# A change to a kernel

A Trainium2 kernel in raw Bass. Each change is traced through the code before it is run; then its result is given, and at the end why.

## The inputs

From the reference program:

~~~python
kernel_name = 'mk_vit_tower_d2_tok_img768_r4_1c9512'
~~~

The reference program's inputs, by name, type and shape:

~~~text
x: float32 [16, 3, 96, 96]
L0_tok_W_proj: float32 [192, 768]
L0_tok_b_proj: float32 [192]
L0_attn_gamma: float32 [192]
L0_attn_beta: float32 [192]
L0_attn_w_qkv: float32 [192, 2304]
L0_attn_w_out: float32 [768, 192]
L0_attn_b_out: float32 [192]
L0_ffn_w_in: float32 [1024, 192]
L0_ffn_g_in: float32 [192]
L0_ffn_w_out: float32 [192, 512]
L0_ffn_g_out: float32 [512]
L1_attn_qkv_weight: float32 [576, 192]
L1_attn_q_bias: float32 [192]
L1_attn_v_bias: float32 [192]
L1_attn_proj_weight: float32 [192, 192]
L1_attn_proj_bias: float32 [192]
L1_attn_ttt_lr_weight: float32 [12, 1, 192]
L1_attn_ttt_lr_bias: float32 [12, 1]
L1_attn_ttt_norm_weight: float32 [12, 16]
L1_attn_ttt_norm_bias: float32 [12, 16]
L1_attn_W1: float32 [12, 16, 16]
L1_attn_b1: float32 [12, 1, 16]
L1_ffn_gate_w: float32 [8, 192]
L1_ffn_w13: float32 [8, 1024, 192]
L1_ffn_w2: float32 [8, 192, 512]
L1_ffn_norm_w: float32 [8, 192]
~~~

## The kernel

This version passes the check below. Parts that the changes do not touch are left out, as marked.

~~~python
import math
from contextlib import ExitStack
import numpy as np
import concourse.bass as bass
from concourse import mybir
F32, BF16, F16, U32 = mybir.dt.float32, mybir.dt.bfloat16, mybir.dt.float16, mybir.dt.uint32
ALU, ACT, AX = mybir.AluOpType, mybir.ActivationFunctionType, mybir.AxisListType
B, NP, D = 16, 36, 192
T = B * NP
CPP = 768
KC = CPP // 128
NT = -(-T // 128)
HF = D // 2
AH, AD = 12, 64
HP = AH // 2
PAIRS = B // 2
FH = 512
TH, TD = 12, 16
G3 = 3
TT = -(-B // G3)
# ... lines 21 to 26 stand in the diff
_at = 0
for _name, _n in [("vb", D), ("b_proj", D), ("lrb", TH), ("b_out", D), ("g_in", D), ("g_out", FH), ("pb", D),
                  ("tg", D), ("tb", D), ("b1", D)]:
    ROWS[_name] = (_at, _n)
    _at += _n
NROW = _at
def rows_of(i):
    return min(128, T - 128 * i)
def tower(nc, d, out):
    ctx = ExitStack()
    with ctx:
# ... lines 38 to 42 left out
        v_scr = nc.dram_tensor("v_scratch", (T, AH * 2 * AD), F16).ap()
        V_W, K_W, WQKV_W = B * HP * 128, HP * B * 72, 2 * 3 * AH * AD
        arenaV = sb("arena_v", [128, V_W])
        arenaK = sb("arena_k", [128, K_W + WQKV_W])
        Vbd = arenaV[0:72, :].bitcast(F16).rearrange("p (b h y c x) -> p b h y c x", b=B, h=HP, y=2, x=2)
        Kbd = arenaK[:, 0:K_W].bitcast(F16).rearrange("p (x h b c) -> p x h b c", x=2, h=HP, b=B)
        wqkv = arenaK[0:HF, K_W:].bitcast(F16).rearrange("p (x j n) -> p x j n", x=2, j=2)
# ... lines 50 to 61 left out
        arena = sb("arena_2", [128, A2W])
# ... lines 63 to 79 left out
        aoT = xpT
        x16 = carve([0], 2, 2, T, rows=HF, dt=F16)
        v_sb = carve(at, NT, AH, AD, 2, dt=F16)
        qT = carve(at, 2, HP, T + 64 - NP, dt=F16)
        woT = carve(at, 2, HP, D, dt=F16)
        P = carve(at, 3, 432)
        P16 = carve(at, 2, 2, 432, dt=F16)
        PT = carve(at, 2, 2, 768, rows=72, dt=F16)
# ... lines 88 to 160 left out
        tri, ones16 = sb("tri", [128, 128], F16), sb("ones16", [128, 128], F16)
        iota = sb("iota", [128, CAP], F16)
        iota8 = sb("iota8", [128, E])
        slot = sb("slot", [SH, 2])
        bmask = sb("bmask", [TR, G3])
        hsel = sb("hsel", [HF, 2, TH], F16)
# ... lines 167 to 173 stand in the diff
        wkn = sb("wkn", [HF, 2, D])
        w1s = sb("w1s", [HF, 2, TD])
        bdw1 = sb("bdw1", [HF + 1, 2, HF])
        wpj = sb("wpj", [HF, 2, D])
        gateT = sb("gateT", [HF, 2, E])
        st, mv = sb("st", [128, NT, 6]), sb("mv", [128, NT, 2])
        arg, rs, half_ = sb("arg", [128, 2 * NT]), sb("rs", [128, 2 * NT]), sb("mhalf", [128, 2 * NT])
        mx, sm, ri = sb("mx", [128, 2, AH]), sb("sm", [128, 2, AH]), sb("ri", [128, 2, AH])
        am, c1, qs = sb("am", [128, NT]), sb("c1", [128, NT]), sb("qs", [128, NT])
        am2, c2, ssq = sb("am2", [128, NT]), sb("c2", [128, NT]), sb("ssq", [128, NT])
        wsum, mw, sw, mwd = sb("wsum", [128, 2]), sb("mw", [128, 2]), sb("sw", [128, 2]), sb("mwd", [128, 2])
# ... lines 185 to 189 left out
        wmean = sb("wmean", [HF, 2])
# ... lines 191 to 193 left out
        ones, nmagic = sb("ones", [128, 1]), sb("nmagic", [128, 1])
# ... lines 195 to 204 left out
        zeroed, idb_made = sem("zeroed"), sem("identity_bf16")
        v_stored, vbd_loaded = sem("v_stored"), [sem(f"v_of_pair{p}_loaded") for p in range(PAIRS)]
        exped, rinved, normed, hbias = sem("exped"), sem("rinved"), sem("normed"), sem("hbias")
        x_round, q_ready, yg_done, sq_done, arg2, pow2, y_round, yi_done = (sem(n) for n in (
            "xi_rounded", "xi_quantised", "y_times_g", "ysq_done", "y_arg", "y_pow", "y_rounded", "yi_quantised"))
        wq_part, wq_sum, wq_done = sem("weight_sums"), sem("weights_rounded"), sem("weights_quantised")
# ... lines 211 to 214 left out
        x_hi, x_lo, wv_hi, wv_lo, wqk_hi, wqk_lo, wo_hi, wo_lo = (sem(n) for n in (
            "patch_hi", "patch_lo", "wv_hi", "wv_lo", "wqk_hi", "wqk_lo", "wo_hi", "wo_lo"))
        xn_hi, xn_lo, q_hi, k_hi, v_hi, p_hi, p_lo, ao_hi = (sem(n) for n in (
# ... lines 218 to 232 left out
        def plan(*key, at=None):
            if at is None:
                at = ring[1][ring[0] % len(ring[1])]
                ring[0] += 1
            use[key] = (at, count[at])
            count[at] += 1
        for i in range(NT):
            plan("embed", i)
        for i in range(NT):
            plan("xnT", i)
# ... lines 243 to 265 stand in the diff
            ("gate", i) for i in range(2, NT)]
        for key, i in FFN_ORDER:
            plan(key, i)
            if key == "gate":
                plan("up", i)
        plan("wz")
        for i in range(NT):
            plan("yiT", i)
            plan("down", i)
        for i in range(NT):
            plan("x1T", i)
        for n in range(2):
            for key in ("B", "A"):
                for t in range(3 * n, 3 * n + 3):
                    plan(key, t)
        for j in range(2):
            for n in range(2):
                plan("Q", j, n)
# ... lines 284 to 315 left out
        def claim(eng, *key):
            b, n = use[key]
            if n:
                eng.wait_ge(free[b], n)
            return bank[b]
        def wait_full(eng, *key):
            b, n = use[key]
            eng.wait_ge(full[b], n + 1)
            return bank[b]
        def wait_evac(eng, *key):
            b, n = use[key]
            eng.wait_ge(free[b], n + 1)
        def fills(ins, *key):
            ins.then_inc(full[use[key][0]], 1)
        def frees(ins, *key):
            ins.then_inc(free[use[key][0]], 1)
# ... lines 332 to 340 left out
            def then(self, ins):
                self.do(ins)
                self.settle()
        def expert_high(pool, e):
            if e == 0:
                wait_full(pool, "PV", PAIRS - 1)
# ... lines 347 to 350 left out
        def negate_high(act, e):
            act.wait_ge(ehi_loaded[e], 32)
            nc.scalar.activation(w13p[e][:, 1], w13p[e][:, 0], ACT.Copy, scale=-1.0).then_inc(negated, 1)
            nc.scalar.activation(w2p[e][:, 1], w2p[e][:, 0], ACT.Copy, scale=-1.0).then_inc(negated, 1)
# ... lines 355 to 360 left out
        def _(sp):
            def load(dst, name, src=None):
                sp.dma_start(dst, d[name] if src is None else src).then_inc(loaded(name), 16)
            for k in range(KC):
                sp.dma_start(xraw[:, k, :], d["xT"][:, k, :]).then_inc(loaded(f"x{k}"), 16)
                sp.dma_start(wpraw[:, k, :], d["wpT"][:, k, :]).then_inc(loaded(f"x{k}"), 16)
# ... lines 367 to 370 left out
            for name, o in (("wv", 2 * AH * AD), ("wk", AH * AD), ("wq", 0)):
                load(wqkvraw[:, :, o:o + AH * AD], name, d["wqkv"][:, :, o:o + AH * AD])
            load(stage13, "w_in")
            load(stage2[:], "w_out2")
# ... lines 375 to 380 left out
            for i in range(NT):
                r = rows_of(i)
                wait_evac(sp, "v", i, 0)
                wait_evac(sp, "v", i, 1)
                sp.dma_start(v_scr[128 * i:128 * i + r, :], v_sb[0:r, i].rearrange("p h c x -> p (h c x)")).then_inc(v_stored, 16)
            sp.wait_ge(v_stored, 16 * NT)
            sp.wait_ge(zeroed, 2)
            src = v_scr.rearrange("(b k) (h y n) -> y k b h n", k=NP, h=HP, y=2)
            for b in range(B):
# ... lines 390 to 396 stand in the diff
                sp.wait_ge(fin, i + 1)
                sp.dma_start(out[128 * i:128 * i + r, :], h[0:r, i, :]).then_inc(stored, 16)
            sp.wait_ge(stored, 16 * NT)
        @block.tensor
        def _(pe):
            mm, tr = nc.tensor.matmul, nc.tensor.transpose
            for i in range(NT):
                claim(pe, "embed", i)
            for k in range(KC):
                pe.wait_ge(x_lo, 2 * k + 2)
                for i in range(NT):
                    r = rows_of(i)
                    for n, (a_, w_) in enumerate(PARTS):
                        ins = mm(at_bank("embed", i)[0:r, 0:D], xpT[:, a_, k, 128 * i:128 * i + r], wp16[:, w_, k, :],
                                 start=k == 0 and n == 0, stop=k == KC - 1 and n == 2)
                    if k == KC - 1:
                        fills(ins, "embed", i)
            pe.wait_ge(loaded("idh"), 16)
            def x_transposed(key, ln, tiles=range(NT)):
                pe.wait_ge(loaded("idf"), 16)
                for i in tiles:
                    r = rows_of(i)
                    bk = claim(pe, key, i)
# ... lines 420 to 422 left out
                    fills(ins, key, i)
            x_transposed("xnT", 0)
            pe.wait_ge(wv_lo, 1)
            for i in range(NT):
                r = rows_of(i)
                pe.wait_ge(xn_lo, i + 1)
                for c in range(2):
                    bk = claim(pe, "v", i, c)
                    for n, (a_, w_) in enumerate(PARTS):
                        for j in range(2):
# ... lines 433 to 459 stand in the diff
                wait_evac(pe, "PV", min(PAIRS - 1, (128 * (i + 1) - 1) // 72))
                bk = claim(pe, "wo", i)
                for hp in range(HP):
                    for n, (a_, w_) in enumerate(PARTS):
# ... lines 464 to 480 stand in the diff
                        pe.wait_ge(ready, p + 1)
# ... lines 482 to 500 stand in the diff
            pe.wait_ge(idb_made, 1)
            def xi_transposed(i):
                r = rows_of(i)
                bk = claim(pe, "xiT", i)
                pe.wait_ge(q_ready, i + 1)
# ... lines 506 to 508 left out
                fills(ins, "xiT", i)
            def gate_up(i):
                r = rows_of(i)
                pe.wait_ge(wq_done, 2)
                wait_evac(pe, "xiT", i)
                for key, o in (("gate", FH), ("up", 0)):
                    bk = claim(pe, key, i)
                    for j in range(2):
                        ins = mm(bk[0:r, :], xiT[:, j, 128 * i:128 * i + r], wiq[:, j, o:o + FH], start=j == 0, stop=j == 1)
                    fills(ins, key, i)
# ... lines 519 to 543 left out
            pe.wait_ge(zeroed, 3)
# ... lines 545 to 732 left out
        def _(dve):
# ... lines 734 to 749 left out
            for k in range(KC):
                dve.wait_ge(x_hi, 2 * k + 2)
                v.tensor_tensor(xpT[:, 1, k, :], xraw[:, k, :], xpT[:, 0, k, :], ALU.subtract).then_inc(x_lo, 1)
                v.tensor_tensor(wp16[:, 1, k, :], wpraw[:, k, :], wp16[:, 0, k, :], ALU.subtract).then_inc(x_lo, 1)
# ... lines 754 to 764 left out
            v.tensor_tensor(wqkv[:, 1, :, 1536:], wqkvraw[:, :, 1536:], wqkv[:, 0, :, 1536:], ALU.subtract).then_inc(wv_lo, 1)
            for i in range(NT):
                r = rows_of(i)
                dve.wait_ge(xn_hi, i + 1)
                v.tensor_tensor(x16[:, 1, :, 128 * i:128 * i + r], xnT[:, :, 128 * i:128 * i + r],
                                x16[:, 0, :, 128 * i:128 * i + r], ALU.subtract).then_inc(xn_lo, 1)
            dve.wait_ge(loaded("w_in"), 16)
            dve.wait_ge(loaded("w_out2"), 16)
            v.tensor_reduce(wsum[0:HF, 0:1], stage13[:, :, :], AX.XY, ALU.add, apply_absolute_value=True).then_inc(wq_part, 1)
            v.tensor_reduce(wsum[:, 1:2], stage2[:, :, :], AX.XY, ALU.add, apply_absolute_value=True).then_inc(wq_part, 1)
            for i in range(NT):
                r = rows_of(i)
                for c in range(2):
                    bk = wait_full(dve, "v", i, c)
                    dve.wait_ge(v_hi, 2 * i + c + 1)
                    frees(v.tensor_tensor(v_sb[0:r, i, 6 * c:6 * c + 6, :, 1], bk[0:r, 0:384].rearrange("p (h c) -> p h c", h=6),
                                          v_sb[0:r, i, 6 * c:6 * c + 6, :, 0], ALU.subtract), "v", i, c)
            dve.wait_ge(loaded("idf"), 16)
            v.tensor_copy(idb[:], idf[:]).then_inc(idb_made, 1)
            bk = wait_full(dve, "wmean")
            st_.do(v.tensor_scalar(mw[:, 0:1], bk[:, 0:1], 1.0 / (2 * FH * D), 1e-5, ALU.mult, ALU.max))
            frees(v.tensor_scalar(mw[:, 1:2], bk[:, 1:2], 1.0 / (FH * D), 1e-5, ALU.mult, ALU.max), "wmean")
            st_.settle()
# ... lines 788 to 818 stand in the diff
                st_.then(v.tensor_reduce(wmean[:, :], w1s[:, :, :], AX.X, ALU.add))
                st_.then(v.tensor_scalar(wmean[:, :], wmean[:, :], 1.0 / TD, None, ALU.mult))
                st_.then(v.tensor_tensor(w1s[:, :, :], w1s[:, :, :], wmean[:, :].unsqueeze(2).broadcast_to([HF, 2, TD]), ALU.subtract))
                for j in range(2):
                    ins = v.tensor_tensor(bdw1[0:HF, j, :].rearrange("p (a b) -> p a b", b=TD),
                                          w1s[:, j, :].unsqueeze(1).broadcast_to([HF, HF // TD, TD]),
# ... lines 825 to 828 left out
                st_.do(v.tensor_tensor(wb[:, :, 0:D], wa[:, :, D:2 * D], wb[:, :, D:2 * D], ALU.subtract))
                st_.do(v.tensor_tensor(gam2[:], row("tg", TR), row("tg", TR), ALU.mult))
                st_.do(v.tensor_tensor(qbt[:], cols[:, 6:8], cols[:, 8:10], ALU.add))
                st_.do(v.tensor_tensor(rowb[:, 0:D], row("tb", TR), row("vb", TR), ALU.subtract))
                st_.do(v.tensor_reduce(b1m[:], row("b1", TR).rearrange("p (a b) -> p a b", b=TD), AX.X, ALU.add))
# ... lines 834 to 839 left out
                st_.then(v.tensor_tensor(b1c[:].rearrange("p (a b) -> p a b", b=TD), row("b1", TR).rearrange("p (a b) -> p a b", b=TD),
                                         b1m[:].unsqueeze(2).broadcast_to([TR, TH, TD]), ALU.subtract))
                st_.do(v.tensor_copy(rowb[:, D:2 * D], b1c[:]))
                v.tensor_copy(bdw1[HF:HF + 1, :, :].rearrange("p j n -> p (j n)"), b1c[HF:HF + 1, :]).then_inc(bdw1_done, 1)
            def residual(i):
                r = rows_of(i)
                bk = wait_full(dve, "wo", i)
                frees(v.tensor_tensor(h[0:r, i, :], bk[0:r, 0:D], h[0:r, i, :], ALU.add), "wo", i)
# ... lines 848 to 860 stand in the diff
                    st_.then(v.tensor_reduce(mx[:, s % 2, :], sv, AX.X, ALU.max))
                    if s >= 3:
# ... lines 863 to 892 stand in the diff
                st_.do(normalise(NT + i + 1, i, last=False))
            residual(4)
            for g0, g1 in ((0, 3), (3, NT)):
                c = slice(g0, g1)
                if g0:
# ... lines 898 to 904 left out
                for i in range(g0, g1):
                    r = rows_of(i)
                    st_.do(v.tensor_reduce(am[0:r, i:i + 1], xc[0:r, i, :], AX.X, ALU.max, apply_absolute_value=True))
                st_.settle()
                st_.then(v.tensor_scalar(am[:, c], am[:, c], 1e-5, None, ALU.max))
                st_.do(v.tensor_scalar(c1[:, c], am[:, c], mwd[:, 0:1], None, ALU.mult))
                st_.then(v.reciprocal(qs[:, c], am[:, c]))
                st_.then(v.tensor_scalar(qs[:, c], qs[:, c], 127.0, None, ALU.mult))
                for i in range(g0, g1):
                    r = rows_of(i)
                    v.tensor_scalar(xc[0:r, i, :], xc[0:r, i, :], qs[0:r, i:i + 1], MAGIC, ALU.mult, ALU.add).then_inc(x_round, 1)
            for s in range(NT + 4):
# ... lines 917 to 925 left out
                if 0 <= s - 2 < NT:
# ... lines 927 to 934 left out
                    v.tensor_scalar(sg[0:r, i % 4, :], sg[0:r, i % 4, :], qs[0:r, i:i + 1], MAGIC, ALU.mult, ALU.add).then_inc(y_round, 1)
# ... lines 936 to 944 left out
                if s == 7:
                    dve.wait_ge(tw_hi, 4)
                    v.tensor_tensor(wb16[:, 1], wb[:, :, :], wb16[:, 0], ALU.subtract).then_inc(tw_lo, 1)
# ... lines 948 to 1013 left out
            def rstd_spread(n):
# ... lines 1015 to 1019 left out
                v.tensor_tensor(e_[:, :, 1, :].rearrange("p t (h c) -> p t h c", c=TD), rb,
                                e_[:, :, 0, :].rearrange("p t (h c) -> p t h c", c=TD), ALU.subtract).then_inc(e_done, 1)
            for n in range(2):
# ... lines 1023 to 1047 left out
                v.tensor_tensor(G16[:, 3 * n:3 * n + 3, 1, :], GG[:, 3 * n:3 * n + 3, :], G16[:, 3 * n:3 * n + 3, 0, :],
                                ALU.subtract).then_inc(tt_glo, 1)
            for t in range(TT + 3):
# ... lines 1051 to 1057 left out
                if 0 <= u < TT:
# ... lines 1059 to 1063 left out
                    v.tensor_tensor(sq16[:, u % 2, 1, :], sqf[:, u % 2, :], sq16[:, u % 2, 0, :], ALU.subtract).then_inc(sq_lo, 1)
# ... lines 1065 to 1104 left out
            for i in range(NT):
                r = rows_of(i)
                v.tensor_scalar(xs[0:r, i, :], h[0:r, i, :], mv[0:r, i, 0:1], rs[0:r, NT + i:NT + i + 1],
                                ALU.subtract, ALU.mult).then_inc(xs_f, 1)
            bk = wait_full(dve, "logits")
            dve.wait_ge(zeroed, 6)
# ... lines 1111 to 1119 left out
            v.tensor_tensor(wts[:, :, 0], top[:, :, 1], top[:, :, 0], ALU.subtract).then_inc(lam, 1)
# ... lines 1121 to 1145 left out
            v.tensor_tensor(cwp[:, :, :, 1], cw[:], cwp[:, :, :, 0], ALU.subtract).then_inc(cw_done, 1)
# ... lines 1147 to 1177 left out
            def z_split(e):
# ... lines 1179 to 1182 left out
                v.tensor_tensor(zp[:, 1], zf[:, :, :], zp[:, 0], ALU.subtract).then_inc(z_done, 1)
                st_.then(v.tensor_tensor(cws[:, e % 2, :], cwx[:, e % 2, :, 0], cwx[:, e % 2, :, 1], ALU.add))
            onehots(0)
            for s in range(E + 1):
# ... lines 1187 to 1193 left out
                if s >= 1:
# ... lines 1195 to 1205 left out
                    v.tensor_tensor(yp[:, 1], yf[:, :, :], yp[:, 0], ALU.subtract).then_inc(yp_done, 1)
                if s < E:
# ... lines 1208 to 1220 left out
                    v.tensor_tensor(actp[:, 1], actf[:, :, :], actp[:, 0], ALU.subtract).then_inc(act_done, 1)
# ... lines 1222 to 1227 left out
        def _(act):
# ... lines 1229 to 1233 left out
            for k in range(KC):
                act.wait_ge(loaded(f"x{k}"), 32)
                a(xpT[:, 0, k, :], xraw[:, k, :], ACT.Copy).then_inc(x_hi, 1)
                a(wp16[:, 0, k, :], wpraw[:, k, :], ACT.Copy).then_inc(x_hi, 1)
            act.wait_ge(loaded("cols"), 16)
            act.wait_ge(loaded("wv"), 16)
            a(wqkv[:, 0, :, 1536:], wqkvraw[:, :, 1536:], ACT.Copy).then_inc(wv_hi, 1)
            act.wait_ge(loaded("wk"), 16)
            a(wqkv[:, 0, :, 768:1536], wqkvraw[:, :, 768:1536], ACT.Copy).then_inc(wqk_hi, 1)
            for i in range(NT):
                r = rows_of(i)
                bk = wait_full(act, "xnT", i)
                for j in range(2):
                    ins = a(xnT[:, j, 128 * i:128 * i + r], bk[0:HF, 128 * j:128 * j + r], ACT.Identity,
                            scale=cols[:, j:j + 1], bias=cols[:, 2 + j:3 + j])
                frees(ins, "xnT", i)
                wait_evac(act, "xnT", i)
                a(x16[:, 0, :, 128 * i:128 * i + r], xnT[:, :, 128 * i:128 * i + r], ACT.Copy).then_inc(xn_hi, 1)
            act.wait_ge(loaded("wq"), 16)
            a(wqkv[:, 0, :, 0:768], wqkvraw[:, :, 0:768], ACT.Copy).then_inc(wqk_hi, 1)
            for i in range(NT):
                r = rows_of(i)
                for c in range(2):
# ... lines 1257 to 1303 stand in the diff
                act.wait_ge(loaded(name), 16)
            a(wa16[:, 0], wa[:, :, :], ACT.Copy).then_inc(tw_hi, 1)
            a(wpj16[:, 0], wpj[:, :, :], ACT.Copy).then_inc(tw_hi, 1)
            def xi_quantised(tiles):
                for i in tiles:
                    r = rows_of(i)
                    act.wait_ge(x_round, i + 1)
                    a(xi[0:r, i, :], xc[0:r, i, :], ACT.Identity, bias=nmagic[0:r, 0:1]).then_inc(q_ready, 1)
                for i in tiles:
                    r = rows_of(i)
                    bk = wait_full(act, "xiT", i)
                    frees(a(xiT[:, :, 128 * i:128 * i + r],
                            bk[0:HF, :].bitcast(BF16)[:, 0:256].rearrange("p (j n) -> p j n", j=2)[:, :, 0:r], ACT.Copy), "xiT", i)
            xi_quantised(range(3))
            for s in range(NT + 3):
# ... lines 1319 to 1337 left out
                if 0 <= s - 2 < NT:
# ... lines 1339 to 1342 left out
                    a(yi[0:r, i % 2, :], sg[0:r, i % 4, :], ACT.Identity, bias=nmagic[0:r, 0:1]).then_inc(yi_done, 1)
                if s == 0:
                    act.wait_ge(bdw1_done, 2)
                    a(base16[:, 0], bdw1[:, :, :], ACT.Copy).then_inc(tw_hi, 1)
                if s == 6:
                    wait_evac(act, "wz")
                    act.wait_ge(loaded("lrT"), 16)
                    a(wb16[:, 0], wb[:, :, :], ACT.Copy).then_inc(tw_hi, 1)
            for i in range(NT):
                r = rows_of(i)
                bk = wait_full(act, "x1T", i)
                a(xnp[:, 0, :, 128 * i:128 * i + r], bk[0:HF, 0:256].rearrange("p (j n) -> p j n", j=2)[:, :, 0:r],
                  ACT.Copy).then_inc(x1_hi, 1)
            def k_high(t):
# ... lines 1357 to 1359 left out
                a(K16[:, t % 3, 0, :], bk[0:TR, 0:D], ACT.Copy).then_inc(k1_hi, 1)
# ... lines 1361 to 1373 left out
            def gradient_high(n):
                act.wait_ge(tt_g, n + 1)
                a(G16[:, 3 * n:3 * n + 3, 0, :], GG[:, 3 * n:3 * n + 3, :], ACT.Copy).then_inc(tt_ghi, 1)
# ... lines 1377 to 1388 left out
            act.wait_ge(zeroed, 5)
            for j in range(2):
                for n in range(2):
                    bk = wait_full(act, "Q", j, n)
                    a(q16[0:HF, 0, j, 288 * n:288 * n + 288], bk[0:HF, 0:288], ACT.Identity, bias=cols[:, 8 + j:9 + j])
                    a(qtb[:, j, 288 * n:288 * n + 288], bk[0:HF, 0:288], ACT.Identity, bias=qbt[:, j:j + 1]).then_inc(q1_hi, 1)
# ... lines 1395 to 1398 left out
            def w_high(t):
# ... lines 1400 to 1403 left out
                a(W16[t % 2][:, 0], Wt[:, t % 2], ACT.Copy).then_inc(w_hi, 1)
            def z_high(u):
                bk = wait_full(act, "Z", u)
                z = bk[0:HF, 0:2 * TR]
                a(zT[:, u], z.rearrange("p (j n) -> p j n", j=2), ACT.Copy).then_inc(z_copied, 1)
# ... lines 1409 to 1439 left out
            for i in range(NT):
                r = rows_of(i)
                act.wait_ge(xs_f, i + 1)
                a(xsp[0:r, 0, i, :], xs[0:r, i, :], ACT.Copy).then_inc(xs_hi, 1)
            act.wait_ge(lam, 1)
            a(wts[:, :, 1], wts[:, :, 0], ACT.Exp).then_inc(ex1, 1)
            table(ACT.Silu)
            negate_high(act, 4)
            for s in range(E):
# ... lines 1449 to 1473 left out
                a(actp[:, 0], actf[:, :, :], ACT.Copy).then_inc(acth, 1)
        @block.gpsimd
        def _(pool):
# ... lines 1477 to 1486 left out
            g.memset(arenaK[:, 0:K_W], 0.0).then_inc(zeroed, 1)
# ... lines 1488 to 1491 left out
            def weight_low(n, w, w16):
                pool.wait_ge(tw_hi, n + 1)
                g.tensor_tensor(w16[:, 1], w[:, :, :], w16[:, 0], ALU.subtract).then_inc(tw_lo, 1)
            for i in range(NT):
                power(ln_arg, i + 1, i, 0, ln_pow)
            for n in range(2):
                pool.wait_ge(wqk_hi, n + 1)
                o = slice(768 - 768 * n, 1536 - 768 * n)
                g.tensor_tensor(wqkv[:, 1, :, o], wqkvraw[:, :, o], wqkv[:, 0, :, o], ALU.subtract).then_inc(wqk_lo, 1)
            pool.wait_ge(wqk_lo, 2)
            pool.wait_ge(wv_lo, 1)
            wait_full(pool, "embed", NT - 1)
            g.memset(arenaV[0:72, :], 0.0).then_inc(zeroed, 1)
# ... lines 1505 to 1508 left out
                ins = g.tensor_tensor(h[0:r, i, :], h[0:r, i, :], row("b_out", r), ALU.add)
                if i < NT - 1:
                    st_.do(ins)
            ins.then_inc(hbias, 1)
            for p in range(PAIRS):
# ... lines 1514 to 1520 stand in the diff
            for i in range(NT):
                power(ln_arg, NT + i + 1, i, 0, ln_pow)
            weight_low(0, wa, wa16)
            weight_low(1, wpj, wpj16)
            for e in range(1, E - 1):
# ... lines 1526 to 1537 left out
            g.memset(xnp[:, :, :, T:], 0.0).then_inc(zeroed, 1)
# ... lines 1539 to 1548 left out
            ins.then_inc(zeroed, 1)
            for t in range(TT):
                wait_evac(pool, "A", t)
                for x, done in enumerate((km_hi, km_lo)):
                    g.tensor_tensor(Km[t][:, x, :, :, 0:HF],
                                    K16[:, t % 3, x, :].rearrange("p (j n) -> p j n", j=2).unsqueeze(1).broadcast_to([TR, G3, 2, HF]),
                                    bmask[:, :].unsqueeze(2).unsqueeze(3).broadcast_to([TR, G3, 2, HF]), ALU.mult).then_inc(done, 1)
                if t == 0:
# ... lines 1557 to 1559 left out
                    g.memset(q16[HF:HF + 1, 0, :, :], 1.0).then_inc(zeroed, 1)
                    pool.wait_ge(zeroed, 5)
                if t == 2:
                    expert_low(pool, 1)
            for t in range(TT):
# ... lines 1565 to 1567 left out
                g.tensor_tensor(W16[t % 2][:, 1], Wt[:, t % 2], W16[t % 2][:, 0], ALU.subtract).then_inc(w_lo, 1)
# ... lines 1569 to 1576 left out
            for i in range(NT):
# ... lines 1578 to 1581 left out
                if i == 1:
                    wait_full(pool, "proj", NT - 1)
                    st_.then(g.memset(lg[:], 0.0))
                    g.memset(posf[:], 0.0).then_inc(zeroed, 1)
# ... lines 1586 to 1607 left out
        "wqkv": tiles(x["L0_attn_w_qkv"], HF),
# ... lines 1609 to 1643 left out
~~~

## The check

Each version is built for the chip and then run in the instruction-level simulator with its race detector on. The run must end, and the outputs must be finite and agree with the reference within bounds. A version can fail by a data race, a semaphore race, a deadlock, NaN or inf, wrong values, a read of memory that it has not written, or a refusal by the build. The simulator fills memory that was never written with NaN and refuses most reads of bytes that still belong to an earlier tile.

## Change 1, to the kernel above

~~~diff
--- before.py
+++ after.py
@@ -21,6 +21,8 @@
 TR = G3 * NP
 E, CAP = 8, int(math.ceil(1.25 * 2 * T / 8))
 SH = CAP // 2
+KCOLS = ((0, T // 2), (T // 2, T))
+QCOLS = ((0, T // 2 + 64 - NP), (T // 2 + 64 - NP, T))
 PARTS = ((0, 0), (0, 1), (1, 0))
 MAGIC = 12582912.0
 ROWS = {}
@@ -167,7 +169,7 @@
         bd = sb("bd", [HF + 1, HF])
         stage_a, stage2 = sb("stage_a", [128, 4 * FH]), sb("stage2", [128, 4, D])
         stage13 = stage_a[0:HF, :].rearrange("p (j n) -> p j n", j=2)
-        woraw = stage_a[:, 0:HP * D].rearrange("p (k n) -> p k n", k=HP)
+        woraw = arenaK[:, K_W:K_W + HP * D].rearrange("p (k n) -> p k n", k=HP)
         wiq, w2q = sb("wiq", [HF, 2, 2 * FH], BF16), sb("w2q", [128, 4, D], BF16)
         wa = sb("wa", [HF, 2, 2 * D])
         wb = sb("wb", [HF, 2, 2 * D + TH])
@@ -243,23 +245,26 @@
         for i in range(NT):
             for c in range(2):
                 plan("v", i, c)
+        plan("wmean")
         for hp in range(HP):
-            if hp == 0:
-                plan("wmean")
-            for n in range(2):
-                plan("k", hp, n)
-            for n in range(2):
-                plan("q", hp, n)
-        for s in range(PAIRS + 3):
-            if s < PAIRS:
-                plan("S", s)
-            if 0 <= s - 2 < PAIRS:
-                plan("PT", s - 2, 0)
-                plan("PT", s - 2, 1)
+            plan("k", hp, 0)
+            plan("q", hp, 0)
+        plan("S", 0)
+        for s in range(PAIRS + 4):
+            if 0 <= s - 4:
+                plan("PV", s - 4)
             if 0 <= s - 3 < PAIRS:
-                plan("PV", s - 3)
+                plan("PT", s - 3, 0)
+                plan("PT", s - 3, 1)
+            if s + 1 < PAIRS:
+                plan("S", s + 1)
+            if s < 3:
+                for hp in (2 * s, 2 * s + 1):
+                    plan("k", hp, 1)
+                    plan("q", hp, 1)
             if s >= PAIRS:
-                plan("wo", s - PAIRS)
+                if s < PAIRS + 3:
+                    plan("wo", s - PAIRS)
         for i in range(3, NT):
             plan("wo", i)
         FFN_ORDER = [("xiT", 0), ("xiT", 1), ("xiT", 2), ("gate", 0), ("gate", 1), ("xiT", 3), ("xiT", 4)] + [
@@ -390,7 +395,7 @@
                 for y_ in range(2):
                     sp.dma_start(Vbd[NP * y_:NP * y_ + NP, b, :, y_].rearrange("p h c x -> p h (c x)"),
                                  src[y_, :, b]).then_inc(vbd_loaded[b // 2], 16)
-            sp.wait_ge(wq_done, 2)
+            wait_full(sp, "q", HP - 1, 1)
             load(woraw, "woT")
             for i in range(NT):
                 r = rows_of(i)
@@ -433,27 +438,23 @@
                             ins = mm(bk[0:r, 0:384], x16[:, a_, j, 128 * i:128 * i + r],
                                      wqkv[:, w_, j, 1536 + 384 * c:1536 + 384 * c + 384], start=n + j == 0, stop=n == 2 and j == 1)
                     fills(ins, "v", i, c)
+            bk = claim(pe, "wmean")
+            pe.wait_ge(wq_part, 2)
+            pe.wait_ge(zeroed, 1)
+            mm(bk[:, 0:1], ones[0:HF, :].broadcast_to([HF, 128]), wsum[0:HF, 0:1], start=True, stop=True)
+            ins = mm(bk[:, 1:2], ones[:, :].broadcast_to([128, 128]), wsum[:, 1:2], start=True, stop=True)
+            fills(ins, "wmean")
+            def keys_queries(hp, n):
+                for key, o, (c0, c1) in (("k", AH * AD, KCOLS[n]), ("q", 0, QCOLS[n])):
+                    bk = claim(pe, key, hp, n)
+                    pe.wait_ge(wqk_lo, 1 if key == "k" else 2)
+                    for m, (a_, w_) in enumerate(PARTS):
+                        for j in range(2):
+                            ins = mm(bk[:, 0:c1 - c0], wqkv[:, w_, j, o + 128 * hp:o + 128 * hp + 128],
+                                     x16[:, a_, j, c0:c1], start=m + j == 0, stop=m == 2 and j == 1)
+                    fills(ins, key, hp, n)
             for hp in range(HP):
-                if hp == 0:
-                    bk = claim(pe, "wmean")
-                    pe.wait_ge(wq_part, 2)
-                    pe.wait_ge(zeroed, 1)
-                    mm(bk[:, 0:1], ones[0:HF, :].broadcast_to([HF, 128]), wsum[0:HF, 0:1], start=True, stop=True)
-                    ins = mm(bk[:, 1:2], ones[:, :].broadcast_to([128, 128]), wsum[:, 1:2], start=True, stop=True)
-                    fills(ins, "wmean")
-                for key, o in (("k", AH * AD), ("q", 0)):
-                    for n in range(2):
-                        bk = claim(pe, key, hp, n)
-                        pe.wait_ge(wqk_lo, 1 if key == "k" else 2)
-                        for m, (a_, w_) in enumerate(PARTS):
-                            for j in range(2):
-                                ins = mm(bk[:, 0:288], wqkv[:, w_, j, o + 128 * hp:o + 128 * hp + 128],
-                                         x16[:, a_, j, 288 * n:288 * n + 288], start=m + j == 0, stop=m == 2 and j == 1)
-                        fills(ins, key, hp, n)
-            for hp in range(HP):
-                for n in range(2):
-                    wait_evac(pe, "k", hp, n)
-                    wait_evac(pe, "q", hp, n)
+                keys_queries(hp, 0)
             def output_projection(i):
                 pe.wait_ge(wo_lo, 1)
                 r = rows_of(i)
@@ -464,17 +465,35 @@
                         ins = mm(bk[0:r, 0:D], aoT[:, a_, hp, 128 * i:128 * i + r], woT[:, w_, hp, :],
                                  start=hp + n == 0, stop=hp == HP - 1 and n == 2)
                 fills(ins, "wo", i)
-            for s in range(PAIRS + 3):
-                if s < PAIRS:
-                    bk = claim(pe, "S", s)
+            def scores(p):
+                if p % 4 == 0:
+                    for hp in range(HP):
+                        wait_evac(pe, "k", hp, p // 4)
+                        wait_evac(pe, "q", hp, p // 4)
+                bk = claim(pe, "S", p)
+                for x in range(2):
+                    b = 2 * p + x
+                    for hp in range(HP):
+                        for n, (a_, w_) in enumerate(PARTS):
+                            ins = mm(bk[64 * x:64 * x + 64, 72 * hp:72 * hp + 72], qT[:, a_, hp, NP * b:NP * b + 64],
+                                     Kbd[:, w_, hp, b, :], start=n == 0, stop=n == 2)
+                fills(ins, "S", p)
+            def values(p):
+                wait_evac(pe, "PT", p, 0)
+                wait_evac(pe, "PT", p, 1)
+                pe.wait_ge(vbd_loaded[p], 16 * 4)
+                bk = claim(pe, "PV", p)
+                for hp in range(HP):
                     for x in range(2):
-                        b = 2 * s + x
-                        for hp in range(HP):
-                            for n, (a_, w_) in enumerate(PARTS):
-                                ins = mm(bk[64 * x:64 * x + 64, 72 * hp:72 * hp + 72], qT[:, a_, hp, NP * b:NP * b + 64],
-                                         Kbd[:, w_, hp, b, :], start=n == 0, stop=n == 2)
-                    fills(ins, "S", s)
-                p = s - 2
+                        for n, (a_, w_) in enumerate(PARTS):
+                            ins = mm(bk[:, 72 * hp + NP * x:72 * hp + NP * x + NP], Vbd[:, 2 * p + x, hp].rearrange("p y c x -> p (y c) x")[:, :, w_],
+                                     PT[:, p % 2, a_, 128 * hp + 64 * x:128 * hp + 64 * x + NP], start=n == 0, stop=n == 2)
+                fills(ins, "PV", p)
+            scores(0)
+            for s in range(PAIRS + 4):
+                if 0 <= s - 4:
+                    values(s - 4)
+                p = s - 3
                 if 0 <= p < PAIRS:
                     for c, ready in enumerate((p_hi, p_lo)):
                         bk = claim(pe, "PT", p, c)
@@ -482,19 +501,12 @@
                         for hp in range(HP):
                             ins = tr(bk[0:72, :].bitcast(F16)[:, 128 * hp:128 * hp + 128], P16[:, p % 2, c, 72 * hp:72 * hp + 72], idh[:])
                         fills(ins, "PT", p, c)
-                p = s - 3
-                if 0 <= p < PAIRS:
-                    wait_evac(pe, "PT", p, 0)
-                    wait_evac(pe, "PT", p, 1)
-                    pe.wait_ge(vbd_loaded[p], 16 * 4)
-                    bk = claim(pe, "PV", p)
-                    for hp in range(HP):
-                        for x in range(2):
-                            for n, (a_, w_) in enumerate(PARTS):
-                                ins = mm(bk[:, 72 * hp + NP * x:72 * hp + NP * x + NP], Vbd[:, 2 * p + x, hp].rearrange("p y c x -> p (y c) x")[:, :, w_],
-                                         PT[:, p % 2, a_, 128 * hp + 64 * x:128 * hp + 64 * x + NP], start=n == 0, stop=n == 2)
-                    fills(ins, "PV", p)
-                if s >= PAIRS:
+                if s + 1 < PAIRS:
+                    scores(s + 1)
+                if s < 3:
+                    for hp in (2 * s, 2 * s + 1):
+                        keys_queries(hp, 1)
+                if PAIRS <= s < PAIRS + 3:
                     output_projection(s - PAIRS)
             for i in range(3, NT):
                 output_projection(i)
@@ -788,31 +800,23 @@
             wait_evac(dve, "wmean")
             st_.do(v.reciprocal(sw[:], mw[:]))
             st_.then(v.tensor_scalar(mwd[:], mw[:], 1.0 / 127.0, None, ALU.mult))
+            def kq_low(hp, n):
+                bk = wait_full(dve, "k", hp, n)
+                dve.wait_ge(k_hi, HP * n + hp + 1)
+                for x in range(2):
+                    o = slice(64 * x, 64 * x + 64)
+                    ins = v.tensor_tensor(Kbd[o, 1, hp, 8 * n:8 * n + 8, NP * x:NP * x + NP],
+                                          bk[o, 0:288].rearrange("p (b k) -> p b k", k=NP),
+                                          Kbd[o, 0, hp, 8 * n:8 * n + 8, NP * x:NP * x + NP], ALU.subtract)
+                frees(ins, "k", hp, n)
+                bk = wait_full(dve, "q", hp, n)
+                dve.wait_ge(q_hi, HP * n + hp + 1)
+                o = slice(*QCOLS[n])
+                frees(v.scalar_tensor_tensor(out=qT[:, 1, hp, o], in0=bk[:, 0:o.stop - o.start], scalar=AD ** -0.5,
+                                             in1=qT[:, 0, hp, o], op0=ALU.mult, op1=ALU.subtract), "q", hp, n)
+            dve.wait_ge(zeroed, 1)
             for hp in range(HP):
-                if hp == 2:
-                    st_.then(v.tensor_scalar(stage2[:], stage2[:], sw[:, 1:2], 1.0, ALU.mult, ALU.min))
-                    v.tensor_scalar(stage2[:], stage2[:], -1.0, MAGIC, ALU.max, ALU.add).then_inc(wq_sum, 1)
-                if hp == 3:
-                    st_.then(v.tensor_scalar(stage13[:], stage13[:], sw[0:HF, 0:1], 1.0, ALU.mult, ALU.min))
-                if hp == 4:
-                    v.tensor_scalar(stage13[:], stage13[:], -1.0, MAGIC, ALU.max, ALU.add).then_inc(wq_sum, 1)
-                for n in range(2):
-                    bk = wait_full(dve, "k", hp, n)
-                    if n == 0:
-                        dve.wait_ge(zeroed, 1)
-                    dve.wait_ge(k_hi, 2 * hp + n + 1)
-                    for x in range(2):
-                        o = slice(64 * x, 64 * x + 64)
-                        ins = v.tensor_tensor(Kbd[o, 1, hp, 8 * n:8 * n + 8, NP * x:NP * x + NP],
-                                              bk[o, 0:288].rearrange("p (b k) -> p b k", k=NP),
-                                              Kbd[o, 0, hp, 8 * n:8 * n + 8, NP * x:NP * x + NP], ALU.subtract)
-                    frees(ins, "k", hp, n)
-                for n in range(2):
-                    bk = wait_full(dve, "q", hp, n)
-                    dve.wait_ge(q_hi, 2 * hp + n + 1)
-                    o = slice(288 * n, 288 * n + 288)
-                    frees(v.scalar_tensor_tensor(out=qT[:, 1, hp, o], in0=bk[:, 0:288], scalar=AD ** -0.5,
-                                                 in1=qT[:, 0, hp, o], op0=ALU.mult, op1=ALU.subtract), "q", hp, n)
+                kq_low(hp, 0)
             def ttt_weights():
                 for name in ("w1s", "bd", "wvT", "wa", "bmask"):
                     dve.wait_ge(loaded(name), 16)
@@ -848,13 +852,14 @@
                 wait_evac(dve, "wo", i)
                 stats(i, 1.0 + 1e-6, 1e-11)
             dve.wait_ge(hbias, 1)
-            for s in range(PAIRS + 3):
-                p = s - 2
+            for s in range(PAIRS + 4):
+                p = s - 1
                 if 0 <= p < PAIRS:
+                    dve.wait_ge(exped, p + 1)
+                    st_.then(v.tensor_reduce(sm[:, p % 2, :], P[:, p % 3, :].rearrange("p (h k) -> p h k", k=NP), AX.X, ALU.add))
                     if p >= 2:
-                        wait_full(dve, "PT", p - 2, 1)
-                    dve.wait_ge(p_hi, p + 1)
-                    v.tensor_tensor(P16[:, p % 2, 1, :], P[:, p % 3, :], P16[:, p % 2, 0, :], ALU.subtract).then_inc(p_lo, 1)
+                        dve.wait_ge(normed, p - 1)
+                    v.reciprocal(ri[:, p % 2, :], sm[:, p % 2, :]).then_inc(rinved, 1)
                 if s < PAIRS:
                     bk = wait_full(dve, "S", s)
                     sv = bk[:, 0:432].rearrange("p (h k) -> p h k", k=NP)
@@ -863,30 +868,33 @@
                         dve.wait_ge(p_lo, s - 2)
                     frees(v.tensor_tensor(P[:, s % 3, :].rearrange("p (h k) -> p h k", k=NP), sv,
                                           mx[:, s % 2, :].unsqueeze(2).broadcast_to([128, AH, NP]), ALU.subtract), "S", s)
-                p = s - 1
-                if 0 <= p < PAIRS:
-                    dve.wait_ge(exped, p + 1)
-                    st_.then(v.tensor_reduce(sm[:, p % 2, :], P[:, p % 3, :].rearrange("p (h k) -> p h k", k=NP), AX.X, ALU.add))
-                    if p >= 2:
-                        dve.wait_ge(normed, p - 1)
-                    v.reciprocal(ri[:, p % 2, :], sm[:, p % 2, :]).then_inc(rinved, 1)
                 p = s - 2
                 if 0 <= p < PAIRS:
-                    bk = wait_full(dve, "PT", p, 1)
                     if p >= 2:
-                        wait_full(dve, "PV", p - 2)
-                    frees(v.tensor_copy(PT[:, p % 2, 1, :], bk[0:72, :].bitcast(F16)[:, 0:768]), "PT", p, 1)
-                p = s - 3
-                if 0 <= p < PAIRS:
+                        wait_full(dve, "PT", p - 2, 1)
+                    dve.wait_ge(p_hi, p + 1)
+                    v.tensor_tensor(P16[:, p % 2, 1, :], P[:, p % 3, :], P16[:, p % 2, 0, :], ALU.subtract).then_inc(p_lo, 1)
+                if s < 3:
+                    for hp in (2 * s, 2 * s + 1):
+                        kq_low(hp, 1)
+                p = s - 4
+                if 0 <= p:
                     bk = wait_full(dve, "PV", p)
                     dve.wait_ge(ao_hi, p + 1)
                     o = slice(72 * p, 72 * p + 72)
                     frees(v.tensor_tensor(aoT[:, 1, :, o], bk[:, 0:432].rearrange("p (h q) -> p h q", h=HP), aoT[:, 0, :, o],
                                           ALU.subtract), "PV", p)
-                if s == 9:
+                if s == 3:
+                    st_.then(v.tensor_scalar(stage2[:], stage2[:], sw[:, 1:2], 1.0, ALU.mult, ALU.min))
+                    v.tensor_scalar(stage2[:], stage2[:], -1.0, MAGIC, ALU.max, ALU.add).then_inc(wq_sum, 1)
+                if s == 4:
+                    st_.then(v.tensor_scalar(stage13[:], stage13[:], sw[0:HF, 0:1], 1.0, ALU.mult, ALU.min))
+                if s == 5:
+                    v.tensor_scalar(stage13[:], stage13[:], -1.0, MAGIC, ALU.max, ALU.add).then_inc(wq_sum, 1)
+                if s == PAIRS + 1:
                     ttt_weights()
-                if s >= PAIRS + 1:
-                    residual(s - PAIRS - 1)
+                if s >= PAIRS + 2:
+                    residual(s - PAIRS - 2)
             residual(2)
             residual(3)
             for i in range(3):
@@ -1257,47 +1265,56 @@
                     bk = wait_full(act, "v", i, c)
                     a(v_sb[0:r, i, 6 * c:6 * c + 6, :, 0], bk[0:r, 0:384].rearrange("p (h c) -> p h c", h=6),
                       ACT.Copy).then_inc(v_hi, 1)
+            def kq_high(hp, n):
+                bk = wait_full(act, "k", hp, n)
+                for x in range(2):
+                    o = slice(64 * x, 64 * x + 64)
+                    ins = a(Kbd[o, 0, hp, 8 * n:8 * n + 8, NP * x:NP * x + NP],
+                            bk[o, 0:288].rearrange("p (b k) -> p b k", k=NP), ACT.Copy)
+                ins.then_inc(k_hi, 1)
+                bk = wait_full(act, "q", hp, n)
+                c0, c1 = QCOLS[n]
+                a(qT[:, 0, hp, c0:c1], bk[:, 0:c1 - c0], ACT.Copy, scale=AD ** -0.5).then_inc(q_hi, 1)
             act.wait_ge(zeroed, 1)
             for hp in range(HP):
-                if hp == 4:
-                    act.wait_ge(wq_sum, 1)
-                    a(w2q[:], stage2[:], ACT.Identity, bias=nmagic[:, 0:1]).then_inc(wq_done, 1)
-                for n in range(2):
-                    bk = wait_full(act, "k", hp, n)
-                    for x in range(2):
-                        o = slice(64 * x, 64 * x + 64)
-                        ins = a(Kbd[o, 0, hp, 8 * n:8 * n + 8, NP * x:NP * x + NP],
-                                bk[o, 0:288].rearrange("p (b k) -> p b k", k=NP), ACT.Copy)
-                    ins.then_inc(k_hi, 1)
-                for n in range(2):
-                    bk = wait_full(act, "q", hp, n)
-                    a(qT[:, 0, hp, 288 * n:288 * n + 288], bk[:, 0:288], ACT.Copy, scale=AD ** -0.5).then_inc(q_hi, 1)
-            act.wait_ge(wq_sum, 2)
-            a(wiq[:], stage13[:], ACT.Identity, bias=nmagic[0:HF, 0:1]).then_inc(wq_done, 1)
-            for s in range(PAIRS + 3):
-                if s < PAIRS:
-                    wait_evac(act, "S", s)
-                    a(P[:, s % 3, :], P[:, s % 3, :], ACT.Exp).then_inc(exped, 1)
+                kq_high(hp, 0)
+            for s in range(PAIRS + 4):
                 p = s - 2
+                if 0 <= p < PAIRS:
+                    act.wait_ge(normed, p + 1)
+                    if p >= 2:
+                        wait_full(act, "PT", p - 2, 0)
+                    a(P16[:, p % 2, 0, :], P[:, p % 3, :], ACT.Copy).then_inc(p_hi, 1)
+                p = s - 4
+                if 0 <= p:
+                    bk = wait_full(act, "PV", p)
+                    a(aoT[:, 0, :, 72 * p:72 * p + 72], bk[:, 0:432].rearrange("p (h q) -> p h q", h=HP),
+                      ACT.Copy).then_inc(ao_hi, 1)
+                p = s - 3
                 if 0 <= p < PAIRS:
                     if p >= 2:
                         wait_full(act, "PV", p - 2)
                     bk = wait_full(act, "PT", p, 0)
                     frees(a(PT[:, p % 2, 0, :], bk[0:72, :].bitcast(F16)[:, 0:768], ACT.Copy), "PT", p, 0)
-                p = s - 1
-                if 0 <= p < PAIRS:
-                    act.wait_ge(normed, p + 1)
-                    if p >= 2:
-                        wait_full(act, "PT", p - 2, 0)
-                    a(P16[:, p % 2, 0, :], P[:, p % 3, :], ACT.Copy).then_inc(p_hi, 1)
+                if s < PAIRS:
+                    wait_evac(act, "S", s)
+                    a(P[:, s % 3, :], P[:, s % 3, :], ACT.Exp).then_inc(exped, 1)
                 p = s - 3
                 if 0 <= p < PAIRS:
-                    bk = wait_full(act, "PV", p)
-                    a(aoT[:, 0, :, 72 * p:72 * p + 72], bk[:, 0:432].rearrange("p (h q) -> p h q", h=HP),
-                      ACT.Copy).then_inc(ao_hi, 1)
-                if s == 4:
+                    bk = wait_full(act, "PT", p, 1)
+                    frees(a(PT[:, p % 2, 1, :], bk[0:72, :].bitcast(F16)[:, 0:768], ACT.Copy), "PT", p, 1)
+                if s < 3:
+                    for hp in (2 * s, 2 * s + 1):
+                        kq_high(hp, 1)
+                if s == 5:
                     act.wait_ge(loaded("woT"), 16)
                     a(woT[:, 0], woraw, ACT.Copy).then_inc(wo_hi, 1)
+                if s == 6:
+                    act.wait_ge(wq_sum, 1)
+                    a(w2q[:], stage2[:], ACT.Identity, bias=nmagic[:, 0:1]).then_inc(wq_done, 1)
+                if s == 8:
+                    act.wait_ge(wq_sum, 2)
+                    a(wiq[:], stage13[:], ACT.Identity, bias=nmagic[0:HF, 0:1]).then_inc(wq_done, 1)
             negate_high(act, 0)
             table(ACT.Silu)
             for name in ("wa", "wpj"):
@@ -1514,7 +1531,7 @@
                 pool.wait_ge(rinved, p + 1)
                 pv = P[:, p % 3, :].rearrange("p (h k) -> p h k", k=NP)
                 g.tensor_tensor(pv, pv, ri[:, p % 2, :].unsqueeze(2).broadcast_to([128, AH, NP]), ALU.mult).then_inc(normed, 1)
-                if p == 4:
+                if p == 6:
                     pool.wait_ge(wo_hi, 1)
                     g.tensor_tensor(woT[:, 1], woraw, woT[:, 0], ALU.subtract).then_inc(wo_lo, 1)
             expert_high(pool, 0)
~~~

### Trace

1. Hunks in order.
   - `KCOLS`, `QCOLS` added. `woraw` moves from `stage_a` to `arenaK[:, K_W:]`.
   - Bank plan reordered: half 0 of k/q, S 0, then a loop of PAIRS+4 with half 1 inside.
   - SP gate of the woT load: `wait_full(sp, "q", HP - 1, 1)` replaces `wq_done`.
   - PE: `keys_queries`, `scores`, `values`, new loop order.
   - DVE: `kq_low` per half; weight rounding moves to s = 3, 4, 5; PT part 1 evacuation goes away; residuals one trip later.
   - ACT: `kq_high` per half; both PT parts; woT at s = 5; w2q and wiq at s = 6 and 8.
   - Pool: woT low part at p = 6 instead of 4.

2. Column ranges. T = 576, so KCOLS = (0,288), (288,576) and QCOLS = (0,316), (316,576). `scores(p)` reads `qT[..., NP*b:NP*b+64]`; p = 3 has b = 7, columns 252 to 316, exactly the end of half 0. p = 4 has b = 8, from 288, and `p % 4 == 0` then waits for evacuation of every half-1 k and q. p = 7 reads up to 604; 576 to 604 was never written by the old evacuation either, so its filler sits in unprinted lines that the diff leaves alone. A 316-column fp32 output fits one 512-value bank. `Kbd` batches 8n to 8n+8 match KCOLS.

3. Does the plan equal PE's claim order? Plan: wmean 0, k/q half 0 at 1 to 12, S0 13; s=0: S1 14, k0' q0' k1' q1' 15–18; s=1: 19–23; s=2: S3 24, 25–28; s=3: PT0 29, 30, S4 31; s=4: PV0 32, PT1 33, 34, S5 35; s=8: PV4, PT5, wo0; s=10: PV6, PT7, wo2; s=11: PV7; then wo3, wo4. PE runs `values(s - 4)`, transposes, `scores(s + 1)`, `keys_queries`, projection for 8 ≤ s < 11. The two agree on every trip.

4. `woraw` over wqkv. `woraw` takes 1152 words; the tail holds 2·3·768 = 4608. It overwrites rows 0–95 of wqkv's first words. Does any reader remain? The v matmuls and k/q matmuls read wqkv; q 5 half 1 (position 28) is the last. The Trainium skill's PSUM page states that matmuls start and complete in program order, so its full count covers them all. ACT, DVE and Pool accesses to wqkv precede through `wv_lo` and `wqk_lo`, which PE awaited. The DMA is ordered. Readers: ACT after `loaded("woT")`, Pool after `wo_hi`; both closed.

5. Old protection `wq_done` guarded stage_a. `stage13` now owns it alone, so dropping that wait costs nothing for this load. `stage13` is read later, at ACT s = 8. Could a visible later overwrite catch it? The printed expert path begins after PV 7, and PV 7 waits on ACT's PT 7 at s = 10, after s = 8.

6. k/q counts. ACT increments `k_hi` hp = 0..5 for half 0 (1 to 6), then half 1 (7 to 12); DVE waits `HP * n + hp + 1`: hp 0, n 1 gives 7. q the same. DVE starts reading a k bank only after ACT's last read, so no bank collision.

7. First trips, for deadlock. DVE s=0 frees S0, then `kq_low` 0', 1'. ACT s=0 waits S0 evacuated, exponentiates, then `kq_high` 0', 1'. No circle. s=1: DVE waits exped 1 (ACT s=0), frees S1. s=2: DVE waits exped 2 (ACT s=1) and p_hi 1, which ACT gives first thing at s=2 after normed 1, from rinved 1 of DVE s=1. The ring size is unprinted; supposing 8 banks, q3' at 23 needs k0' at 15, and k5' at 27 needs S2 at 19, freed on DVE s=2 before its half-1 work.

8. Middle trip s=4. DVE: exped 4 comes from ACT s=3, whose exp follows PT 0,0 but precedes PT 0,1. PT 0,0 needs p_hi 1. DVE S4 needs p_lo 2, its own s=3. P16 low of p=2 needs PT 0,1 full, issued by PE at s=3. PV0 needs ao_hi 1, ACT s=4, which needs PE `values(0)`, which needs ACT's two PT 0 evacuations at s=3. PT 0,1 there needs p_lo 1, DVE s=2. Every edge points backward.

9. Late trips. wo0 at s=8 needs `wo_lo`: Pool p=6 needs rinved 7 (DVE s=7) and wo_hi (ACT s=5). Projection 0 needs PV 127//72 = 1, projection 2 needs PV 5, projection 3 PV 7, all filled earlier in PE order. wo2 at 58 under 8 banks needs wo0 freed by `residual(0)`, DVE s=10, whose preceding PV6 is already position 55. `residual(1)` is at s=11, then 2, 3 and 4: each once.

10. Moved buffers. P16 high: ACT overwrites slot p%2 for p+2 at s = p+4; DVE's read of it finished by p_lo p+1, and ACT passed PT p,1 full at s = p+3, which implies that. P16 low waits PT p−2,1 full. PT part 1 is now written by ACT after `wait_full(act, "PV", p - 2)` in the same trip, which covers both parts. P slot: S s waits p_lo s−2, so high and low reads of s−3 have ended. ri keeps its `normed` wait.

11. aoT aliases xpT, and x16 is carved from offset 0, so aoT may lie on x16, which half 1 still reads up to s=2. ACT first writes aoT after PV0 full, position 32, after every k/q matmul on PE; DVE waits the same bank. Closed. P is written at s=0 while x16 lives; its `carve(at, ...)` follows v_sb, qT and woT, so it stands away from qT; where `at` starts is left out.

12. Weight rounding. `sw` is settled by the following `st_.then`; stage2's first pass settles before the second. stage13's s=4 pass is settled before s=5. `wq_sum` 1 is stage2 and 2 is stage13, the order in which ACT waits. wmean keeps both its waits.

13. Nothing traced fails. The riskiest new access is woT landing in wqkv, closed by `wait_full(sp, "q", HP - 1, 1)`; the remaining doubt is in unprinted carves and aliases. The forecast is a pass.

Verdict before the run: it passes the check (chance of passing: 83 in 100).

### Result

The version passed the check. It also gave the right result on a Trainium2 chip.

## Why change 1 passed

A near version failed with a data race:

~~~text
RaceCondition: Single-core race (core 0)
READ(arena_2) without proper synchronization with prior op WRITE(arena_2) which is Activation instruction #69, but this READ is only synchronized with Activation instructions through #65.
Prior Instruction I-4716 : ACT Activation wait:S[bank1_filled]>=6 out=[dt.float16@arena_2_set+16088:[[32000, 128], [1, 288]]] in=[dt.float32@bank1_set:[[512, 128], [1, 288]], 0, 0.125, 0] func=ActivationFunctionType.Copy  update:S[q_hi]++1
[cut]
~~~

From that version to this one:

~~~diff
--- before.py
+++ after.py
@@ -22,4 +22,6 @@
 E, CAP = 8, int(math.ceil(1.25 * 2 * T / 8))
 SH = CAP // 2
+KCOLS = ((0, T // 2), (T // 2, T))
+QCOLS = ((0, T // 2 + 64 - NP), (T // 2 + 64 - NP, T))
 PARTS = ((0, 0), (0, 1), (1, 0))
 MAGIC = 12582912.0
@@ -444,11 +446,11 @@
             fills(ins, "wmean")
             def keys_queries(hp, n):
-                for key, o in (("k", AH * AD), ("q", 0)):
+                for key, o, (c0, c1) in (("k", AH * AD, KCOLS[n]), ("q", 0, QCOLS[n])):
                     bk = claim(pe, key, hp, n)
                     pe.wait_ge(wqk_lo, 1 if key == "k" else 2)
                     for m, (a_, w_) in enumerate(PARTS):
                         for j in range(2):
-                            ins = mm(bk[:, 0:288], wqkv[:, w_, j, o + 128 * hp:o + 128 * hp + 128],
-                                     x16[:, a_, j, 288 * n:288 * n + 288], start=m + j == 0, stop=m == 2 and j == 1)
+                            ins = mm(bk[:, 0:c1 - c0], wqkv[:, w_, j, o + 128 * hp:o + 128 * hp + 128],
+                                     x16[:, a_, j, c0:c1], start=m + j == 0, stop=m == 2 and j == 1)
                     fills(ins, key, hp, n)
             for hp in range(HP):
@@ -810,6 +812,6 @@
                 bk = wait_full(dve, "q", hp, n)
                 dve.wait_ge(q_hi, HP * n + hp + 1)
-                o = slice(288 * n, 288 * n + 288)
-                frees(v.scalar_tensor_tensor(out=qT[:, 1, hp, o], in0=bk[:, 0:288], scalar=AD ** -0.5,
+                o = slice(*QCOLS[n])
+                frees(v.scalar_tensor_tensor(out=qT[:, 1, hp, o], in0=bk[:, 0:o.stop - o.start], scalar=AD ** -0.5,
                                              in1=qT[:, 0, hp, o], op0=ALU.mult, op1=ALU.subtract), "q", hp, n)
             dve.wait_ge(zeroed, 1)
@@ -1272,5 +1274,6 @@
                 ins.then_inc(k_hi, 1)
                 bk = wait_full(act, "q", hp, n)
-                a(qT[:, 0, hp, 288 * n:288 * n + 288], bk[:, 0:288], ACT.Copy, scale=AD ** -0.5).then_inc(q_hi, 1)
+                c0, c1 = QCOLS[n]
+                a(qT[:, 0, hp, c0:c1], bk[:, 0:c1 - c0], ACT.Copy, scale=AD ** -0.5).then_inc(q_hi, 1)
             act.wait_ge(zeroed, 1)
             for hp in range(HP):
~~~

The easiest place to break is `scores(p)`: its stationary slice `qT[:, a_, hp, NP * b:NP * b + 64]` is 64 columns wide although a batch owns 36. At p = 3, b = 7 it spans columns 252 to 316. `scores(3)` is issued in trip s = 2, and the half-1 waits, `wait_evac(pe, "q", hp, p // 4)` with `p % 4 == 0`, only come at p = 4.

The rule is in the code: every column that pairs 0 to 3 read must be written by the half whose evacuation p = 0 awaits. `QCOLS` does this, giving half 0 the columns 0 to 316.

The near version cut q at 288, so columns 288 to 316 came from the half-1 copy. When PE reaches `scores(3)` it has issued the half-1 q matmuls of hp 0 to 3 only, and nothing there awaits all the half-1 copies: PE's bank claims can cover some of them, but not every one. The message fits: a 288-column ACT `Copy` with scale 0.125 that increments `q_hi` writes `arena_2`, and a read there is synchronised only through Activation #65, short of #69. The reading instruction is cut off, so `scores(3)` is likely, not named. The lines that differ are the column bounds in PE, DVE and ACT. The earlier kernel was safe with 288 because PE awaited every k and q evacuation before any score.

The trace in hindsight. The forecast was right. Step 2 decided it: it computed 7·36 + 64 = 316, matched it to the end of half 0, and placed the half-1 waits at p = 4. Steps 7 and 9 rest on a guessed ring of 8 banks; step 11 on an unprinted carve start; step 5 on partly left-out expert lines; step 2 on unprinted filler for columns 576 to 604. The pass settles for the check that these left-out parts hold no fault it detects, including the move of `woraw` over wqkv.

To carry over. When a producer is split into halves so that its consumer can start early, compute the last column each consumer reads, padding of the operand included, and check that the half awaited before that consumer wrote it.
